# A change to a kernel

A Trainium2 kernel in Tile for eight cores. Each change is traced through the code before it is run; then its result is given, and at the end why.

## The inputs

From the reference program:

~~~python
kernel_name = 'mk_seq_postln_d1_jaxref_r8_890d24'
~~~

The reference program's inputs, by name, type and shape, before any split over the cores:

~~~text
L0_attn_hidden_states: bfloat16 [8, 256, 256]
L0_attn_Wq: bfloat16 [3072, 256]
L0_attn_Wkva: bfloat16 [128, 256]
L0_attn_kv_a_norm_weight: bfloat16 [64]
L0_attn_Wkvb: bfloat16 [4096, 64]
L0_attn_Wo: bfloat16 [256, 2048]
L0_attn_cos: bfloat16 [1, 64]
L0_attn_sin: bfloat16 [1, 64]
L0_ffn_w_gate: bfloat16 [1024, 256]
L0_ffn_w_up: bfloat16 [1024, 256]
L0_ffn_w_down: bfloat16 [256, 1024]
~~~

## The kernel

This version passes the check below.

~~~python
import contextlib
from concourse import mybir
from concourse.kernels.custom_comms.operand import DstId, remote_transfer
from concourse.libnrt import (
    PhysicalAddress,
    get_dma_mask_from_physical,
    logical_to_physical_core_id,
)
BF = mybir.dt.bfloat16
F32 = mybir.dt.float32
ALU = mybir.AluOpType
ACT = mybir.ActivationFunctionType
AX = mybir.AxisListType
SCALE = 192.0 ** -0.5
RMS_EPS = 1e-6
LN_EPS = 1e-5
P = 128
NEG = -1e30
GROUPS = [list(range(8))]
LAST = [range(1, 4), range(4, 8)]
ORDER = """
eq1:A m3:P6 s10:P7 x10:D em3:A m2:P1 em2:A s00:P0 e10b:A e10a:A q3:P6 m5:P1 x00:D m4:P2 eq3:D q2:P3 e00a:A
em4:A em5:D s11:P6 s13:P7 eq2:A m6:P1 x11:D x13:D e00b:A em6:A s01:P3 x01:D q4:P0 q5:P1 m7:P2 e11b:A p00a:P4
eq4:D p10a:P5 e11a:A p00b:P e13a:A e01b:A s12:P0 eq5:D ep00:D x12:D p10b:P s02:P1 e01a:A x02:D em7:A p01a:P4
p01b:P p11a:P2 e13b:A e12a:A e12b:A e02a:A ep01:D s14:P3 p11b:P ep10:D a00:P7 q7:P6 a01:P4 e02b:A q6:P5
r00:D s15:P0 eq7:A ep11:D x14:D r01:D p12a:P1 p02a:P6 p13a:P2 n00:D p12b:P x15:D p13b:P ep12:D t00:P7 n01:D
eq6:A s03:P5 e14b:A e14a:A x03:D e15b:A e15a:A N1:P3 eN1:A et00:D e03a:A p02b:P ep13:D s16:P4 e03b:A p14a:P0
p14b:P ep02:D p15a:P1 t01:P7 N2:P3 N3:P2 ep14:D a02:P6 p03a:P0 p03b:P eN2:A x16:D a11:P5 et01:A p15b:P r02:D
ep03:D s17:P3 n02:D eN3:A e16a:A a03:P0 N0:P7 ep15:D t02:P6 r03:D x17:D e16b:A a10:P2 p16a:P1 eN0:A n03:D
p16b:P r10:D et02:A a12:P4 r12:D r11:D o00:P7 t03:P0 o01:P e17a:A o02:P p17a:P6 e17b:A n10:D ep16:A et03:D
o03:P n11:D o04:P p17b:P t11:P1 n12:D ep17:A t10:P5 bna0:D a1h6:P4 et10:A aga0:D r1h6:D et11:A vea0:D pwa0:G
a1h7:P6 t12:P0 o10:P5 et12:A o11:P n1h6:D r1h7:D n1h7:D t1h6:P6 t1h7:P0 tsa0:D o12:P et1h6:D xt0:P7 et1h7:D
lt1:A o13:P o14:P ext0:D bna1:D y0i:P0 aga1:D vea1:D gu00:P7 pwa1:G si00:A gu01:P6 g00:D si01:A gu02:P1
tsa1:D si02:A gu03:P4 si03:A xt1:P5 g01:D d00:P d01:P g02:D ext1:A d02:P gu10:P5 g03:D d03:P gu12:P4 si10:A
bnb0:D agb0:D gu11:P1 si12:A si11:A gu13:P6 g10:D veb0:D g12:D pwb0:G g11:D y1i:P5 si13:A lt2:A d10:P
 d11:P g13:D d12:P d13:P bnb1:D agb1:D mine0:D sq:A rc:D mine1:D
"""
def root_route(arm):
    rank = arm.logical % 8
    root = logical_to_physical_core_id(arm.logical - rank, arm.node_id_4, trn_type="TRN2")
    return rank, root, get_dma_mask_from_physical(arm.pa.phys, root)
def root_arrivals(arm, ranks):
    root = logical_to_physical_core_id(arm.logical, arm.node_id_4, trn_type="TRN2")
    total = 0
    for r in ranks:
        peer = logical_to_physical_core_id(arm.logical + r, arm.node_id_4, trn_type="TRN2")
        total += bin(get_dma_mask_from_physical(peer, root)).count("1")
    return total
def input_shard_spec():
    return {"L0_attn_hidden_states": (("core_a", "core_b", "hbm"), None, None)}
def kernel(tc, ins, outs):
    nc = tc.nc
    out = outs[0]
    x = ins["L0_attn_hidden_states"]
    wq = ins["L0_attn_Wq"]
    wkva = ins["L0_attn_Wkva"]
    wnorm = ins["L0_attn_kv_a_norm_weight"]
    wkvb = ins["L0_attn_Wkvb"]
    wo = ins["L0_attn_Wo"]
    cos = ins["L0_attn_cos"]
    sin = ins["L0_attn_sin"]
    wg = ins["L0_ffn_w_gate"]
    wu = ins["L0_ffn_w_up"]
    wd = ins["L0_ffn_w_down"]
    with (
        tc.sbuf_pool(name="const", bufs=1) as cp,
    ):
        x2 = x.rearrange("b t d -> (b t) d")
        tiny = cp.tile([P, 1], F32, name="tiny")
        nc.vector.memset(tiny[:], 0.0)
        nc.scalar.activation(out=tiny[:], in_=tiny[:], func=ACT.Exp)
        wkva_n = cp.tile([P, 256], BF, name="wkva_n")
        nc.sync.dma_start(out=wkva_n[:], in_=wkva[:, :])
        xT = cp.tile([P, 2, 256], BF, name="xT")
        nc.scalar.dma_start_transpose(out=xT[:], in_=x2)
        csc = cp.tile([64, 2], BF, name="csc")
        nc.gpsimd.dma_start(out=csc[:, 0:1], in_=cos.rearrange("o d -> d o"))
        nc.gpsimd.dma_start(out=csc[:, 1:2], in_=sin.rearrange("o d -> d o"))
        ident = cp.tile([P, P], BF, name="ident")
        nc.gpsimd.memset(ident[:], 1.0)
        nc.gpsimd.affine_select(
            out=ident[:], in_=ident[:], pattern=[[1, P]], compare_op=ALU.is_equal,
            fill=0.0, base=0, channel_multiplier=-1)
        wn = cp.tile([P, 64], BF, name="wn")
        nc.gpsimd.dma_start(out=wn[:], in_=wnorm.rearrange("(o d) -> o d", o=1).to_broadcast([P, 64]))
        wkvb_r = wkvb.rearrange("(h t d) l -> d h t l", h=16, t=2)
        wq_r = wq.rearrange("(h e) c -> e h c", h=16)
        wk = [cp.tile([P, 8, 64], BF, name=f"wk{i}") for i in range(2)]
        wqn = [cp.tile([P, 4, 256], BF, name=f"wqn{i}") for i in range(4)]
        wqp = [cp.tile([P, 4, 256], BF, name=f"wqp{i}") for i in range(2)]
        wq_pp = wq.rearrange("(p t e) c -> t e p c", t=2, e=192)
        def load_pe(eng, i, lo, hi):
            if hi - lo == 1:
                eng.dma_start(out=wqp[i][:, lo, :], in_=wq_pp[:, P:192, 4 * i + lo, :])
            else:
                for t in range(2):
                    eng.dma_start(out=wqp[i][t * 64:(t + 1) * 64, lo:hi, :], in_=wq_pp[t, P:192, 4 * i + lo:4 * i + hi, :])
        nc.sync.dma_start(out=wk[0][:, 0:4, :], in_=wkvb_r[:, 0:4, 0, :])
        nc.sync.dma_start(out=wqn[0][:], in_=wq_r[0:P, 0:4, :])
        load_pe(nc.sync, 0, 0, 1)
        load_pe(nc.sync, 0, 1, 2)
        nc.scalar.dma_start(out=wk[0][:, 4:8, :], in_=wkvb_r[:, 4:8, 0, :])
        nc.scalar.dma_start(out=wqn[1][:], in_=wq_r[0:P, 4:8, :])
        load_pe(nc.sync, 0, 2, 4)
        nc.sync.dma_start(out=wk[1][:], in_=wkvb_r[:, 8:16, 0, :])
        load_pe(nc.sync, 1, 0, 4)
        for i in (2, 3):
            nc.sync.dma_start(out=wqn[i][:], in_=wq_r[0:P, i * 4:(i + 1) * 4, :])
        xn = cp.tile([P, 2, 256], BF, name="xn")
        nc.sync.dma_start(out=xn[:], in_=x2.rearrange("(b p) d -> p b d", p=P))
        wv = cp.tile([P, 16, 64], BF, name="wv")
        nc.sync.dma_start(out=wv[:], in_=wkvb_r[:, :, 1, :])
        woT = cp.tile([P, 16, 256], BF, name="woT")
        wgT = cp.tile([P, 2, 1024], BF, name="wgT")
        wuT = cp.tile([P, 2, 1024], BF, name="wuT")
        wdT = cp.tile([P, 8, 256], BF, name="wdT")
        nc.sync.dma_start_transpose(out=woT[:], in_=wo[:, :])
        nc.sync.dma_start_transpose(out=wgT[:], in_=wg[:, :])
        nc.sync.dma_start_transpose(out=wuT[:], in_=wu[:, :])
        nc.sync.dma_start_transpose(out=wdT[:], in_=wd[:, :])
        sh = cp.tile([64, 2, 32], BF, name="sh")
        nc.gpsimd.memset(sh[:, 0, :], 1.0)
        nc.gpsimd.memset(sh[:, 1, :], -1.0)
        nc.gpsimd.affine_select(
            out=sh[:, 0, :], in_=sh[:, 0, :], pattern=[[1, 32]],
            compare_op=ALU.is_equal, fill=0.0, base=32, channel_multiplier=-1)
        nc.gpsimd.affine_select(
            out=sh[:, 1, :], in_=sh[:, 1, :], pattern=[[1, 32]],
            compare_op=ALU.is_equal, fill=0.0, base=0, channel_multiplier=-1)
        nhalf = cp.tile([P, 2], F32, name="nhalf")
        nc.gpsimd.memset(nhalf[:], -0.5)
        eps_t = cp.tile([P, 1], F32, name="eps_t")
        nc.gpsimd.memset(eps_t[:], LN_EPS)
        kn = cp.tile([P, 2, 66], BF, name="kn")
        nc.gpsimd.memset(kn[:, :, 64:65], 1.0)
        cmask = cp.tile([P, 4, P], BF, name="cmask")
        nc.gpsimd.memset(cmask[:], 0.0)
        nc.gpsimd.affine_select(
            out=cmask[:], in_=cmask[:], pattern=[[0, 4], [-1, P]],
            compare_op=ALU.is_ge, fill=NEG, base=0, channel_multiplier=1)
        every = [cp.tile([P, 8, 256], BF, name=f"every{b}") for b in range(2)]
        AT = cp.tile([P, 8, 2, P], BF, name="AT")
        N = cp.tile([P, 8, 256], BF, name="N")
        qT = [cp.tile([P, 2, 256], BF, name=f"qT{p}") for p in range(8)]
        mine = [cp.tile([P, 256], BF, name=f"mine{b}") for b in range(2)]
        kT = cp.tile([P, 256], BF, name="kT")
        warm_in = cp.tile([P, 512], BF, name="warm_in")
        nc.vector.memset(warm_in[:], 0.0)
        with contextlib.ExitStack() as stack:
            stack.enter_context(tc.manual_schedule(engines={
                mybir.EngineType.PE, mybir.EngineType.Activation, mybir.EngineType.DVE, mybir.EngineType.Pool}))
            banks = [stack.enter_context(tc.psum_pool(name=f"bank{i}", bufs=1)) for i in range(8)]
            def psum(i, shape, dtype, name):
                return banks[i].tile(shape, dtype, tag=f"bank{i}", name=name)
            def sb(shape, dtype, name):
                return cp.tile(shape, dtype, name=name)
            def copy(eng, out, in_):
                (nc.scalar.copy if eng == "A" else nc.vector.tensor_copy)(out=out, in_=in_)
            def warm(tile_, n):
                for _ in range(n):
                    nc.tensor.matmul(tile_[:], lhsT=warm_in[:, 0:P], rhs=warm_in[:], start=True, stop=True)
            V = {}
            def pe_m(bank, p):
                m_ps = psum(bank, [P, 2, 2, 2, 64], F32, "m_ps")
                for c in range(2):
                    cl = slice(c * P, (c + 1) * P)
                    nc.tensor.matmul(m_ps[:, c, :, 0, :], lhsT=wqp[p // 4][:, p % 4, cl], rhs=ident[:], start=True, stop=True)
                    for t in range(2):
                        h = 2 * p + t
                        nc.tensor.matmul(m_ps[:, c, t, 1, :], lhsT=wqn[h // 4][:, h % 4, cl],
                                         rhs=wk[h // 8][:, h % 8, :], start=True, stop=True)
                V["m", p] = m_ps
            def ev_m(eng, p):
                M = V["M", p] = sb([P, 2, 2, P], BF, f"M{p}")
                copy(eng, M[:].rearrange("p a b c -> p (a b c)"), V["m", p][:].rearrange("p a b c d -> p (a b c d)"))
            def pe_q(bank, p):
                q_ps = V["q", p] = psum(bank, [P, 2, 256], F32, "q_ps")
                for t in range(2):
                    for c in range(2):
                        nc.tensor.matmul(q_ps[:, t, :], lhsT=V["M", p][:, c, t, :], rhs=xT[:, c, :],
                                         start=(c == 0), stop=(c == 1))
            def ev_q(eng, p):
                copy(eng, qT[p][:].rearrange("p a b -> p (a b)"), V["q", p][:].rearrange("p a b -> p (a b)"))
            def pe_s0(bank, g):
                s_ps = V["s0", g] = psum(bank, [P, 4, P], F32, "s0_ps")
                for t in range(4):
                    nc.tensor.matmul(s_ps[:, t, :], lhsT=qT[2 * g + t // 2][:, t % 2, 0:P], rhs=kT[:, 0:P],
                                     start=(t == 0), stop=False)
                nc.tensor.matmul(s_ps[:].rearrange("p a b -> p (a b)"), lhsT=ident[:],
                                 rhs=cmask[:].rearrange("p a b -> p (a b)"), start=False, stop=True)
            def pe_s1(bank, p):
                s_ps = V["s1", p] = psum(bank, [P, 2, 256], F32, "s1_ps")
                for t in range(2):
                    nc.tensor.matmul(s_ps[:, t, :], lhsT=qT[p][:, t, P:256], rhs=kT[:], start=(t == 0), stop=False)
                nc.tensor.matmul(s_ps[:, :, P:256], lhsT=ident[:], rhs=cmask[:, 0:2, :], start=False, stop=True)
            def dve_max(blk, i):
                n = 2 if blk else 4
                nmx = V["nmx", blk, i] = sb([P, n], F32, f"nmx{blk}_{i}")
                nc.vector.tensor_reduce(out=nmx[:], in_=V[f"s{blk}", i][:], axis=AX.X, op=ALU.max, negate=True)
                V["pr", blk, i] = sb([P, n, (blk + 1) * P], BF, f"pr{blk}_{i}")
            def act_exp(blk, i, half):
                n = 1 if blk else 2
                for t in range(half * n, half * n + n):
                    nc.scalar.activation(out=V["pr", blk, i][:, t, :], in_=V[f"s{blk}", i][:, t, :], func=ACT.Exp,
                                         bias=V["nmx", blk, i][:, t:t + 1])
            def pe_pt(bank, blk, i, half):
                if half == 0:
                    V["pt", blk, i] = psum(bank, [P, 4, P], BF, "pt_ps")
                pr = V["pr", blk, i][:].rearrange("p t k -> p (t k)")
                for k in (2 * half, 2 * half + 1):
                    nc.tensor.transpose(V["pt", blk, i][:, k, :], pr[:, k * P:(k + 1) * P], ident[:])
            def ev_pt(eng, blk, i):
                pT = V["pT", blk, i] = sb([P, 4, P], BF, f"pT{blk}_{i}")
                copy(eng, pT[:].rearrange("p a b -> p (a b)"), V["pt", blk, i][:].rearrange("p a b -> p (a b)"))
            def heads(tag):
                if tag[1] == "h":
                    return 1, int(tag[2]), 1
                return int(tag[0]), 2 * int(tag[1]), 2
            def pe_a(bank, tag):
                blk, p0, np_ = heads(tag)
                a_ps = V["a", tag] = psum(bank, [P, 2 * np_, 65], F32, "a_ps")
                for t in range(2 * np_):
                    if blk:
                        for j in range(2):
                            nc.tensor.matmul(a_ps[:, t, :], lhsT=V["pT", 1, p0 + t // 2][:, 2 * (t % 2) + j, :],
                                             rhs=kn[:, j, 0:65], start=(j == 0), stop=(j == 1))
                    else:
                        nc.tensor.matmul(a_ps[:, t, :], lhsT=V["pT", 0, p0 // 2][:, t, :], rhs=kn[:, 0, 0:65],
                                         start=True, stop=True)
            def dve_r(tag):
                r = V["r", tag] = sb([P, 2 * heads(tag)[2]], F32, f"r{tag}")
                nc.vector.reciprocal(out=r[:], in_=V["a", tag][:, :, 64])
            def dve_n(tag):
                n = 2 * heads(tag)[2]
                An = V["An", tag] = sb([P, n, 64], BF, f"An{tag}")
                nc.vector.tensor_tensor(out=An[:], in0=V["a", tag][:, :, 0:64],
                                        in1=V["r", tag][:].unsqueeze(2).to_broadcast([P, n, 64]), op=ALU.mult)
            def pe_t(bank, tag):
                n = heads(tag)[2]
                t_ps = V["t", tag] = psum(bank, [P, n, P], BF, "t_ps")
                for i in range(n):
                    nc.tensor.transpose(t_ps[:, i, :], V["An", tag][:, 2 * i:2 * i + 2, :].rearrange("p a b -> p (a b)"), ident[:])
            def ev_t(eng, tag):
                blk, p0, n = heads(tag)
                copy(eng, AT[:, p0:p0 + n, blk, :], V["t", tag][:])
            def pe_N(bank, i):
                n_ps = V["n", i] = psum(bank, [P, 2, 256], F32, "n_ps")
                for pp in range(2):
                    for t in range(2):
                        h = 4 * i + 2 * pp + t
                        nc.tensor.matmul(n_ps[t * 64:(t + 1) * 64, pp, :], lhsT=wv[:, h, :], rhs=woT[:, h, :],
                                         start=True, stop=True)
            def ev_N(eng, i):
                copy(eng, N[:, 2 * i:2 * i + 2, :].rearrange("p a b -> p (a b)"), V["n", i][:].rearrange("p a b -> p (a b)"))
            def pe_o(bank, b, k):
                if k == 0:
                    V["o", b] = psum(bank, [P, 256], F32, "o_ps")
                    nc.tensor.matmul(V["o", b][:], lhsT=ident[:], rhs=xn[:, b, :], start=True, stop=False)
                lo, hi = [(0, 2), (2, 4), (4, 6), (6, 7), (7, 8)][k]
                for p in range(lo, hi):
                    nc.tensor.matmul(V["o", b][:], lhsT=AT[:, p, b, :], rhs=N[:, p, :], start=False, stop=(p == 7))
            def ln_ps(w, b):
                return V["o" if w == "a" else "y", b][:]
            def dve_bn(w, b):
                st = V["st", w, b] = sb([P, 6], F32, f"st{w}{b}")
                nc.vector.bn_stats(out=st[:], in_=ln_ps(w, b))
            def dve_ag(w, b):
                mv = V["mv", w, b] = sb([P, 2], F32, f"mv{w}{b}")
                nc.vector.bn_aggr(out=mv[:], in_=V["st", w, b][:])
            def dve_ve(w, b):
                ve = V["ve", w, b] = sb([P, 1], F32, f"ve{w}{b}")
                nc.vector.tensor_scalar(out=ve[:], in0=V["mv", w, b][:, 1:2], scalar1=LN_EPS, scalar2=None, op0=ALU.add)
            def pool_pw(w, b):
                rstd = V["rstd", w, b] = sb([P, 1], F32, f"rstd{w}{b}")
                V["pw", w, b] = nc.gpsimd.tensor_tensor(out=rstd[:], in0=V["ve", w, b][:], in1=nhalf[:, 0:1], op=ALU.pow)
            def dve_scale(w, b, dst):
                nc.vector.tensor_scalar(out=dst[:], in0=ln_ps(w, b), scalar1=V["mv", w, b][:, 0:1],
                                        scalar2=V["rstd", w, b][:], op0=ALU.subtract, op1=ALU.mult)
            def dve_x1(b):
                V["x1", b] = sb([P, 256], BF, f"x1_{b}")
                dve_scale("a", b, V["x1", b])
            def act_sq():
                sd = V["sd"] = sb([P, 1], F32, "sd")
                nc.scalar.activation(out=sd[:], in_=V["mv", "b", 1][:, 1:2], func=ACT.Sqrt, bias=eps_t[:])
            def dve_rc():
                V["rstd", "b", 1] = sb([P, 1], F32, "rstdb1")
                nc.vector.reciprocal(out=V["rstd", "b", 1][:], in_=V["sd"][:])
            def act_load(func, name):
                nc.scalar.activation(out=sb([P, 1], F32, name)[:], in_=tiny[:], func=func)
            def pe_xt(bank, b):
                xt_ps = V["xt", b] = psum(bank, [P, 2, P], BF, "xt_ps")
                for c in range(2):
                    nc.tensor.transpose(xt_ps[:, c, :], V["x1", b][:, c * P:(c + 1) * P], ident[:])
            def ev_xt(eng, b):
                x1T = V["x1T", b] = sb([P, 2, P], BF, f"x1T{b}")
                copy(eng, x1T[:], V["xt", b][:])
                V["gT", b] = sb([P, 8, P], BF, f"gT{b}")
            def pe_y(bank, b):
                V["y", b] = psum(bank, [P, 256], F32, "y_ps")
                nc.tensor.matmul(V["y", b][:], lhsT=ident[:], rhs=V["x1", b][:], start=True, stop=False)
            def pe_gu(bank, b, k2):
                gu = V["gu", b, k2] = psum(bank, [P, 2, 2, P], F32, "gu")
                for i, w in enumerate((wgT, wuT)):
                    for kk in range(2):
                        k = 2 * k2 + kk
                        for c in range(2):
                            nc.tensor.matmul(gu[:, i, kk, :], lhsT=w[:, c, k * P:(k + 1) * P], rhs=V["x1T", b][:, c, :],
                                             start=(c == 0), stop=(c == 1))
            def act_silu(b, k2):
                th = V["th", b, k2] = sb([P, 2, P], F32, f"th{b}_{k2}")
                nc.scalar.activation(out=th[:], in_=V["gu", b, k2][:, 0, :, :], func=ACT.Silu)
            def dve_g(b, k2):
                nc.vector.tensor_tensor(out=V["gT", b][:, 2 * k2:2 * k2 + 2, :], in0=V["gu", b, k2][:, 1, :, :],
                                        in1=V["th", b, k2][:], op=ALU.mult)
            def pe_d(b, k2):
                for k in (2 * k2, 2 * k2 + 1):
                    nc.tensor.matmul(V["y", b][:], lhsT=V["gT", b][:, k, :], rhs=wdT[:, k, :], start=False, stop=(k == 7))
            warm_ps = psum(0, [P, 512], F32, "warm_ps")
            warm(warm_ps, 4)
            wT_ps = psum(1, [P, 2, P], BF, "wT_ps")
            for c in range(2):
                nc.tensor.transpose(wT_ps[:, c, :], wkva_n[:, c * P:(c + 1) * P], ident[:])
            wkvaT = sb([P, 2, P], BF, "wkvaT")
            nc.vector.tensor_copy(out=wkvaT[:], in_=wT_ps[:])
            csf = sb([64, 2], F32, "csf")
            nc.vector.tensor_copy(out=csf[:], in_=csc[:])
            rsin = sb([64, 64], BF, "rsin")
            nc.vector.tensor_scalar(out=rsin[:], in0=sh[:].rearrange("p a b -> p (a b)"), scalar1=csf[:, 1:2], scalar2=None, op0=ALU.mult)
            Rm = sb([64, 64], BF, "Rm")
            nc.vector.scalar_tensor_tensor(out=Rm[:], in0=ident[0:64, 0:64], scalar=csf[:, 0:1], in1=rsin[:],
                                           op0=ALU.mult, op1=ALU.add)
            warm(warm_ps, 2)
            ckv = psum(2, [P, 2, 64], F32, "ckv")
            for b in range(2):
                for c in range(2):
                    nc.tensor.matmul(ckv[:, b, :], lhsT=xT[:, c, b * P:(b + 1) * P], rhs=wkvaT[:, c, 0:64],
                                     start=(c == 0), stop=(c == 1))
            ss = sb([P, 2], F32, "ss")
            for b in range(2):
                nc.scalar.activation(out=sb([P, 64], F32, f"sqj{b}")[:], in_=ckv[:, b, :], func=ACT.Square, scale=0.125,
                                     accum_out=ss[:, b:b + 1])
            nc.vector.tensor_scalar(out=ss[:], in0=ss[:], scalar1=RMS_EPS, scalar2=None, op0=ALU.add)
            rs = sb([P, 2], F32, "rs")
            nc.gpsimd.tensor_tensor(out=rs[:], in0=ss[:], in1=nhalf[:], op=ALU.pow)
            for b in range(2):
                nc.gpsimd.memset(every[b][:], 0.0)
            pe_ps = psum(3, [64, 256], F32, "pe_ps")
            for c in range(2):
                nc.tensor.matmul(pe_ps[:], lhsT=wkvaT[:, c, 64:128], rhs=xT[:, c, :], start=(c == 0), stop=(c == 1))
            peT = sb([64, 256], BF, "peT")
            nc.scalar.copy(out=peT[:], in_=pe_ps[:])
            g_ps = psum(1, [64, 64], F32, "g_ps")
            nc.tensor.matmul(g_ps[:], lhsT=Rm[:], rhs=Rm[:], start=True, stop=True)
            G = sb([64, 64], BF, "G")
            nc.vector.tensor_copy(out=G[:], in_=g_ps[:])
            pe_m(4, 0)
            ev_m("A", 0)
            pe_m(5, 1)
            ev_m("A", 1)
            kT_ps = psum(7, [P, 2, P], F32, "kT_ps")
            nc.tensor.matmul(kT_ps[0:64, :, :].rearrange("p a b -> p (a b)"), lhsT=G[:], rhs=peT[:], start=True, stop=True)
            pe_q(6, 0)
            ev_q("A", 0)
            for b in range(2):
                nc.vector.scalar_tensor_tensor(out=kn[:, b, 0:64], in0=ckv[:, b, :], scalar=rs[:, b:b + 1],
                                               in1=wn[:], op0=ALU.mult, op1=ALU.mult)
            for b in range(2):
                nc.tensor.matmul(kT_ps[64:128, b, :], lhsT=kn[:, b, 0:64], rhs=ident[:], start=True, stop=True)
            nc.vector.tensor_scalar(out=kT[:], in0=kT_ps[:].rearrange("p a b -> p (a b)"), scalar1=SCALE, scalar2=None, op0=ALU.mult)
            pe_q(0, 1)
            LN = {"bn": dve_bn, "ag": dve_ag, "ve": dve_ve, "pw": pool_pw}
            ONE = {"lt1": lambda: act_load(ACT.Silu, "lt1"), "lt2": lambda: act_load(ACT.Sqrt, "lt2"), "sq": act_sq, "rc": dve_rc,
                   "mine0": lambda: dve_scale("b", 0, mine[0]), "mine1": lambda: dve_scale("b", 1, mine[1])}
            for token in ORDER.split():
                name, where = token.split(":")
                eng, bank = where[0], int(where[1:] or -1)
                d = [int(ch) for ch in name if ch.isdigit()]
                if name in ONE:
                    ONE[name]()
                elif name[:2] in LN and name[2] in "ab":
                    LN[name[:2]](name[2], d[0])
                elif name[:3] == "tsa":
                    dve_x1(d[0])
                elif name[:3] == "ext":
                    ev_xt(eng, d[0])
                elif name[:2] == "xt":
                    pe_xt(bank, d[0])
                elif name[:2] == "gu":
                    pe_gu(bank, *d)
                elif name[:2] == "si":
                    act_silu(*d)
                elif name[:2] == "em":
                    ev_m(eng, d[0])
                elif name[:2] == "eq":
                    ev_q(eng, d[0])
                elif name[:2] == "eN":
                    ev_N(eng, d[0])
                elif name[:2] == "ep":
                    ev_pt(eng, *d)
                elif name[:2] == "et":
                    ev_t(eng, name[2:])
                elif name[0] == "e":
                    act_exp(*d, "ab".index(name[-1]))
                elif name[0] == "m":
                    pe_m(bank, d[0])
                elif name[0] == "q":
                    pe_q(bank, d[0])
                elif name[0] == "s":
                    (pe_s1 if d[0] else pe_s0)(bank, d[1])
                elif name[0] == "x":
                    dve_max(*d)
                elif name[0] == "p":
                    pe_pt(bank, *d, "ab".index(name[-1]))
                elif name[0] == "a":
                    pe_a(bank, name[1:])
                elif name[0] == "r":
                    dve_r(name[1:])
                elif name[0] == "n":
                    dve_n(name[1:])
                elif name[0] == "t":
                    pe_t(bank, name[1:])
                elif name[0] == "N":
                    pe_N(bank, d[0])
                elif name[0] == "o":
                    pe_o(bank, *d)
                elif name[0] == "y":
                    pe_y(bank, d[0])
                elif name[0] == "g":
                    dve_g(*d)
                elif name[0] == "d":
                    pe_d(*d)
                else:
                    raise ValueError(token)
            pw = V["pw", "a", 1]
            tc.hold_ready_signals(GROUPS, pw.ins if hasattr(pw, "ins") else pw)
        with tc.collective(replica_groups=GROUPS, shared_outs=[every[0][:], every[1][:]], sems=3) as cc:
            for arm in tc.SwitchCoreId([mybir.EngineType.Pool], n=256):
                rank, root, mask = root_route(arm)
                if rank == 0:
                    cc.wait_entry_barrier(synchronizes=[every[0][:], every[1][:]])
                    cc.wait_inc(cc.sems[0], root_arrivals(arm, range(1, 8)), acquire=[every[0][:]])
                else:
                    pa = PhysicalAddress.from_phys(root)
                    for b in range(2):
                        cc.remote_dma_fused([remote_transfer(
                            dst_ids=[DstId(rid=pa.rid, pnc=pa.pnc)],
                            dma_engine_mask=mask,
                            remote_sem=cc.sems[0 if b == 0 else 1 if rank in LAST[0] else 2].sem,
                            src=mine[b][:],
                            dst=every[b][:, rank, :],
                        )])
            for i, ranks in enumerate(LAST):
                for arm in tc.SwitchCoreId([mybir.EngineType.Pool], n=256):
                    if arm.logical % 8 == 0:
                        cc.wait_inc(cc.sems[1 + i], root_arrivals(arm, ranks),
                                    acquire=[every[1][:, ranks[0]:ranks[-1] + 1, :]])
        rows = [out[:, b * P:(b + 1) * P, :].rearrange("r p d -> p r d") for b in range(2)]
        with tc.manual_schedule(engines={mybir.EngineType.SP}):
            for b in range(2):
                nc.sync.dma_start(out=rows[b][:, 0, :], in_=mine[b][:])
            nc.sync.dma_start(out=rows[0][:, 1:8, :], in_=every[0][:, 1:8, :])
            for ranks in LAST:
                nc.sync.dma_start(out=rows[1][:, ranks[0]:ranks[-1] + 1, :], in_=every[1][:, ranks[0]:ranks[-1] + 1, :])
~~~

## The check

Each version is built for the chip and then run in the instruction-level simulator with its race detector on. The run must end, and the outputs must be finite and agree with the reference within bounds. A version can fail by a data race, a semaphore race, a deadlock, NaN or inf, wrong values, a read of memory that it has not written, or a refusal by the build. The simulator fills memory that was never written with NaN and refuses most reads of bytes that still belong to an earlier tile. Tile gives a tile its slot at its first write; tiles of one tag take their slots in the order in which the code first writes them, while other ready work may be reordered; a deadlock over slots is found when the kernel is built. The race detector takes semaphore waits and drains, with what follows from them, as order. Queue order serves between TensorE's matmuls and transposes, except in the row-tile case below; on another engine it does not order a compute instruction's write after an earlier compute instruction's read, whatever the distance. It also counts as data races, when nothing orders them, two engines on one PSUM bank and 32-partition quadrant, reads included; two matmuls from different row tiles of one tiling mode into one bank and quadrant; and two Pool instructions in which different Q7 cores both read or both write the same 16 partitions, the cores being counted from each operand's start partition. A wait on an engine's compute instruction covers its earlier compute instructions. Most reads of SBUF or PSUM bytes last written under another tensor's name are refused, padding included.

## Change 1, to the kernel above

~~~diff
--- before.py
+++ after.py
@@ -19,21 +19,23 @@
 GROUPS = [list(range(8))]
 LAST = [range(1, 4), range(4, 8)]
 ORDER = """
-eq1:A m3:P6 s10:P7 x10:D em3:A m2:P1 em2:A s00:P0 e10b:A e10a:A q3:P6 m5:P1 x00:D m4:P2 eq3:D q2:P3 e00a:A
-em4:A em5:D s11:P6 s13:P7 eq2:A m6:P1 x11:D x13:D e00b:A em6:A s01:P3 x01:D q4:P0 q5:P1 m7:P2 e11b:A p00a:P4
-eq4:D p10a:P5 e11a:A p00b:P e13a:A e01b:A s12:P0 eq5:D ep00:D x12:D p10b:P s02:P1 e01a:A x02:D em7:A p01a:P4
-p01b:P p11a:P2 e13b:A e12a:A e12b:A e02a:A ep01:D s14:P3 p11b:P ep10:D a00:P7 q7:P6 a01:P4 e02b:A q6:P5
-r00:D s15:P0 eq7:A ep11:D x14:D r01:D p12a:P1 p02a:P6 p13a:P2 n00:D p12b:P x15:D p13b:P ep12:D t00:P7 n01:D
-eq6:A s03:P5 e14b:A e14a:A x03:D e15b:A e15a:A N1:P3 eN1:A et00:D e03a:A p02b:P ep13:D s16:P4 e03b:A p14a:P0
-p14b:P ep02:D p15a:P1 t01:P7 N2:P3 N3:P2 ep14:D a02:P6 p03a:P0 p03b:P eN2:A x16:D a11:P5 et01:A p15b:P r02:D
-ep03:D s17:P3 n02:D eN3:A e16a:A a03:P0 N0:P7 ep15:D t02:P6 r03:D x17:D e16b:A a10:P2 p16a:P1 eN0:A n03:D
-p16b:P r10:D et02:A a12:P4 r12:D r11:D o00:P7 t03:P0 o01:P e17a:A o02:P p17a:P6 e17b:A n10:D ep16:A et03:D
-o03:P n11:D o04:P p17b:P t11:P1 n12:D ep17:A t10:P5 bna0:D a1h6:P4 et10:A aga0:D r1h6:D et11:A vea0:D pwa0:G
-a1h7:P6 t12:P0 o10:P5 et12:A o11:P n1h6:D r1h7:D n1h7:D t1h6:P6 t1h7:P0 tsa0:D o12:P et1h6:D xt0:P7 et1h7:D
-lt1:A o13:P o14:P ext0:D bna1:D y0i:P0 aga1:D vea1:D gu00:P7 pwa1:G si00:A gu01:P6 g00:D si01:A gu02:P1
-tsa1:D si02:A gu03:P4 si03:A xt1:P5 g01:D d00:P d01:P g02:D ext1:A d02:P gu10:P5 g03:D d03:P gu12:P4 si10:A
-bnb0:D agb0:D gu11:P1 si12:A si11:A gu13:P6 g10:D veb0:D g12:D pwb0:G g11:D y1i:P5 si13:A lt2:A d10:P
- d11:P g13:D d12:P d13:P bnb1:D agb1:D mine0:D sq:A rc:D mine1:D
+csf:D ck:P0 sqB:A rsn:D sqA:A w1:P1 Rm:D ss:D pws:G m0:P2 gg:P1 eG:D pe:P3 m1:P1 em0:A knn:D q0:P2 epe:A
+kTp:P3 em1:A kTk:P ekT:D q1:P1 eq0:A m3:P2 s10:P3 eq1:A m2:P0 s11:P1 x10:D x11:D em3:A s00:P4 q3:P2 em2:A
+e10b:A q2:P0 e10a:A x00:D e11a:A m5:P3 eq3:D m4:P5 e11b:A m7:P1 e00b:A e00a:A em4:A s13:P2 m6:P6 p00a:P4
+em6:A eq2:D s01:P0 em5:A p00b:P p10a:P5 em7:D x13:D e13b:A x01:D ep00:D p10b:P e01a:A s12:P6 q5:P3 a00:P4
+q6:P1 p01a:P7 e01b:A x12:D e12a:A eq5:D p01b:P ep10:D q7:P0 s15:P3 e13a:A eq6:A r00:D p11a:P5 ep01:D e12b:A
+p12a:P7 a01:P1 eq7:A n00:D x15:D r01:D s16:P2 e15a:A p12b:P x16:D ep12:D q4:P6 s03:P0 e15b:A N0:P3 eq4:A
+p11b:P n01:D e16a:A t01:P1 x03:D e16b:A s02:P6 p15a:P2 et01:D eN0:A t00:P1 p13a:P7 p15b:P ep11:D x02:D
+e03b:A s14:P5 p13b:P e03a:A s17:P3 ep15:D et00:D x14:D p03a:P0 e02a:A p03b:P N3:P1 o00:P2 e02b:A p02a:P4
+e14a:A ep03:D p02b:P e14b:A a03:P0 N1:P6 ep13:D N2:P5 ep02:D a02:P4 a10:P7 x17:D eN3:A eN1:A r02:D r03:D
+eN2:A p14a:P1 n02:D p14b:P n03:D a11:P6 ep14:A o01:P t02:P5 e17a:A r10:D p16a:P4 t03:P0 r11:D a12:P1 et02:D
+n11:D r12:D n10:D et03:A p16b:P o02:P o03:P e17b:A o04:P p17a:P0 n12:D ep16:A bna0:D p17b:P t10:P7 et10:D
+t11:P3 a1h6:P4 ep17:A a1h7:P0 aga0:D t12:P7 o10:P1 r1h6:D et11:A vea0:D n1h6:D o11:P et12:A t1h6:P7 pwa0:G
+r1h7:D n1h7:D lt1:A t1h7:P0 tsa0:D et1h6:D o12:P xt0:P2 et1h7:D o13:P ext0:D o14:P y0i:P0 bna1:D gu00:P2
+aga1:D gu01:P7 vea1:D gu02:P4 gu03:P3 si00:A pwa1:G g00:D tsa1:D xt1:P1 si01:A si02:A si03:A g01:D g02:D
+d00:P ext1:A g03:D d01:P d02:P gu10:P1 d03:P gu11:P3 si10:A gu12:P4 gu13:P7 y1i:P2 si11:A bnb0:D g10:D d10:P
+si12:A si13:A lt2:A agb0:D veb0:D g11:D pwb0:G d11:P g12:D d12:P g13:D d13:P mine0:D bnb1:D agb1:D sq:A rc:D
+mine1:D
 """
 def root_route(arm):
     rank = arm.logical % 8
@@ -96,8 +98,9 @@
                 for t in range(2):
                     eng.dma_start(out=wqp[i][t * 64:(t + 1) * 64, lo:hi, :], in_=wq_pp[t, P:192, 4 * i + lo:4 * i + hi, :])
         nc.sync.dma_start(out=wk[0][:, 0:4, :], in_=wkvb_r[:, 0:4, 0, :])
-        nc.sync.dma_start(out=wqn[0][:], in_=wq_r[0:P, 0:4, :])
+        nc.sync.dma_start(out=wqn[0][:, 0:2, :], in_=wq_r[0:P, 0:2, :])
         load_pe(nc.sync, 0, 0, 1)
+        nc.sync.dma_start(out=wqn[0][:, 2:4, :], in_=wq_r[0:P, 2:4, :])
         load_pe(nc.sync, 0, 1, 2)
         nc.scalar.dma_start(out=wk[0][:, 4:8, :], in_=wkvb_r[:, 4:8, 0, :])
         nc.scalar.dma_start(out=wqn[1][:], in_=wq_r[0:P, 4:8, :])
@@ -322,61 +325,75 @@
                 nc.tensor.transpose(wT_ps[:, c, :], wkva_n[:, c * P:(c + 1) * P], ident[:])
             wkvaT = sb([P, 2, P], BF, "wkvaT")
             nc.vector.tensor_copy(out=wkvaT[:], in_=wT_ps[:])
+            warm(warm_ps, 1)
+            def pe_ck(bank):
+                ckv = V["ckv"] = psum(bank, [P, 2, 64], F32, "ckv")
+                for b in range(2):
+                    for c in range(2):
+                        nc.tensor.matmul(ckv[:, b, :], lhsT=xT[:, c, b * P:(b + 1) * P], rhs=wkvaT[:, c, 0:64],
+                                         start=(c == 0), stop=(c == 1))
+            ss = sb([P, 2], F32, "ss")
+            rs = sb([P, 2], F32, "rs")
             csf = sb([64, 2], F32, "csf")
-            nc.vector.tensor_copy(out=csf[:], in_=csc[:])
             rsin = sb([64, 64], BF, "rsin")
-            nc.vector.tensor_scalar(out=rsin[:], in0=sh[:].rearrange("p a b -> p (a b)"), scalar1=csf[:, 1:2], scalar2=None, op0=ALU.mult)
             Rm = sb([64, 64], BF, "Rm")
-            nc.vector.scalar_tensor_tensor(out=Rm[:], in0=ident[0:64, 0:64], scalar=csf[:, 0:1], in1=rsin[:],
-                                           op0=ALU.mult, op1=ALU.add)
-            warm(warm_ps, 2)
-            ckv = psum(2, [P, 2, 64], F32, "ckv")
-            for b in range(2):
+            G = sb([64, 64], BF, "G")
+            peT = sb([64, 256], BF, "peT")
+            def act_sq_ck(b):
+                nc.scalar.activation(out=sb([P, 64], F32, f"sqj{b}")[:], in_=V["ckv"][:, b, :], func=ACT.Square, scale=0.125,
+                                     accum_out=ss[:, b:b + 1])
+            def dve_ss():
+                nc.vector.tensor_scalar(out=ss[:], in0=ss[:], scalar1=RMS_EPS, scalar2=None, op0=ALU.add)
+            def pool_rs():
+                nc.gpsimd.tensor_tensor(out=rs[:], in0=ss[:], in1=nhalf[:], op=ALU.pow)
+                for b in range(2):
+                    nc.gpsimd.memset(every[b][:], 0.0)
+            def dve_kn():
+                for b in range(2):
+                    nc.vector.scalar_tensor_tensor(out=kn[:, b, 0:64], in0=V["ckv"][:, b, :], scalar=rs[:, b:b + 1],
+                                                   in1=wn[:], op0=ALU.mult, op1=ALU.mult)
+            def dve_csf():
+                nc.vector.tensor_copy(out=csf[:], in_=csc[:])
+            def dve_rsin():
+                nc.vector.tensor_scalar(out=rsin[:], in0=sh[:].rearrange("p a b -> p (a b)"), scalar1=csf[:, 1:2],
+                                        scalar2=None, op0=ALU.mult)
+            def dve_Rm():
+                nc.vector.scalar_tensor_tensor(out=Rm[:], in0=ident[0:64, 0:64], scalar=csf[:, 0:1], in1=rsin[:],
+                                               op0=ALU.mult, op1=ALU.add)
+            def pe_G(bank):
+                V["G"] = psum(bank, [64, 64], F32, "g_ps")
+                nc.tensor.matmul(V["G"][:], lhsT=Rm[:], rhs=Rm[:], start=True, stop=True)
+            def pe_pe(bank):
+                V["pe"] = psum(bank, [64, 256], F32, "pe_ps")
                 for c in range(2):
-                    nc.tensor.matmul(ckv[:, b, :], lhsT=xT[:, c, b * P:(b + 1) * P], rhs=wkvaT[:, c, 0:64],
-                                     start=(c == 0), stop=(c == 1))
-            ss = sb([P, 2], F32, "ss")
-            for b in range(2):
-                nc.scalar.activation(out=sb([P, 64], F32, f"sqj{b}")[:], in_=ckv[:, b, :], func=ACT.Square, scale=0.125,
-                                     accum_out=ss[:, b:b + 1])
-            nc.vector.tensor_scalar(out=ss[:], in0=ss[:], scalar1=RMS_EPS, scalar2=None, op0=ALU.add)
-            rs = sb([P, 2], F32, "rs")
-            nc.gpsimd.tensor_tensor(out=rs[:], in0=ss[:], in1=nhalf[:], op=ALU.pow)
-            for b in range(2):
-                nc.gpsimd.memset(every[b][:], 0.0)
-            pe_ps = psum(3, [64, 256], F32, "pe_ps")
-            for c in range(2):
-                nc.tensor.matmul(pe_ps[:], lhsT=wkvaT[:, c, 64:128], rhs=xT[:, c, :], start=(c == 0), stop=(c == 1))
-            peT = sb([64, 256], BF, "peT")
-            nc.scalar.copy(out=peT[:], in_=pe_ps[:])
-            g_ps = psum(1, [64, 64], F32, "g_ps")
-            nc.tensor.matmul(g_ps[:], lhsT=Rm[:], rhs=Rm[:], start=True, stop=True)
-            G = sb([64, 64], BF, "G")
-            nc.vector.tensor_copy(out=G[:], in_=g_ps[:])
-            pe_m(4, 0)
-            ev_m("A", 0)
-            pe_m(5, 1)
-            ev_m("A", 1)
-            kT_ps = psum(7, [P, 2, P], F32, "kT_ps")
-            nc.tensor.matmul(kT_ps[0:64, :, :].rearrange("p a b -> p (a b)"), lhsT=G[:], rhs=peT[:], start=True, stop=True)
-            pe_q(6, 0)
-            ev_q("A", 0)
-            for b in range(2):
-                nc.vector.scalar_tensor_tensor(out=kn[:, b, 0:64], in0=ckv[:, b, :], scalar=rs[:, b:b + 1],
-                                               in1=wn[:], op0=ALU.mult, op1=ALU.mult)
-            for b in range(2):
-                nc.tensor.matmul(kT_ps[64:128, b, :], lhsT=kn[:, b, 0:64], rhs=ident[:], start=True, stop=True)
-            nc.vector.tensor_scalar(out=kT[:], in0=kT_ps[:].rearrange("p a b -> p (a b)"), scalar1=SCALE, scalar2=None, op0=ALU.mult)
-            pe_q(0, 1)
+                    nc.tensor.matmul(V["pe"][:], lhsT=wkvaT[:, c, 64:128], rhs=xT[:, c, :], start=(c == 0), stop=(c == 1))
+            def pe_kt_pe(bank):
+                V["kT"] = psum(bank, [P, 2, P], F32, "kT_ps")
+                nc.tensor.matmul(V["kT"][0:64, :, :].rearrange("p a b -> p (a b)"), lhsT=G[:], rhs=peT[:], start=True, stop=True)
+            def pe_kt_lora():
+                for b in range(2):
+                    nc.tensor.matmul(V["kT"][64:128, b, :], lhsT=kn[:, b, 0:64], rhs=ident[:], start=True, stop=True)
+            def dve_kt():
+                nc.vector.tensor_scalar(out=kT[:], in0=V["kT"][:].rearrange("p a b -> p (a b)"), scalar1=SCALE, scalar2=None, op0=ALU.mult)
             LN = {"bn": dve_bn, "ag": dve_ag, "ve": dve_ve, "pw": pool_pw}
-            ONE = {"lt1": lambda: act_load(ACT.Silu, "lt1"), "lt2": lambda: act_load(ACT.Sqrt, "lt2"), "sq": act_sq, "rc": dve_rc,
+            ONE = {"sqA": lambda: act_sq_ck(0), "sqB": lambda: act_sq_ck(1), "ss": dve_ss, "pws": pool_rs, "csf": dve_csf,
+                   "rsn": dve_rsin, "Rm": dve_Rm, "knn": dve_kn, "kTk": pe_kt_lora, "ekT": dve_kt,
+                   "lt1": lambda: act_load(ACT.Silu, "lt1"), "lt2": lambda: act_load(ACT.Sqrt, "lt2"), "sq": act_sq, "rc": dve_rc,
                    "mine0": lambda: dve_scale("b", 0, mine[0]), "mine1": lambda: dve_scale("b", 1, mine[1])}
+            OPEN = {"ck": pe_ck, "gg": pe_G, "pe": pe_pe, "kTp": pe_kt_pe,
+                    "w1": lambda bank: warm(psum(bank, [P, 512], F32, "warm_ps"), 1)}
             for token in ORDER.split():
                 name, where = token.split(":")
                 eng, bank = where[0], int(where[1:] or -1)
                 d = [int(ch) for ch in name if ch.isdigit()]
                 if name in ONE:
                     ONE[name]()
+                elif name in OPEN:
+                    OPEN[name](bank)
+                elif name == "eG":
+                    copy(eng, G[:], V["G"][:])
+                elif name == "epe":
+                    copy(eng, peT[:], V["pe"][:])
                 elif name[:2] in LN and name[2] in "ab":
                     LN[name[:2]](name[2], d[0])
                 elif name[:3] == "tsa":
~~~

### Trace

1. The diff, hunk by hunk.
 - `ORDER`: rewritten. It now holds the former prelude as tokens (`csf ck sqB rsn sqA w1 Rm ss pws m0 gg eG pe m1 em0 knn q0 epe kTp em1 kTk ekT q1 eq0`) and new bank numbers for all later PE tokens. It touches PSUM tags bank0 to bank7.
 - Loads: `wqn[0]` comes in two DMAs, columns 0:2 and 2:4 of dim 1, with `load_pe(nc.sync, 0, 0, 1)` between them.
 - Prelude: the inline code becomes functions. `warm(warm_ps, 1)` replaces `warm(warm_ps, 2)`, and `w1` opens one more warm tile in bank 1. The SBUF tiles `ss, rs, csf, rsin, Rm, G, peT` keep their shapes.
 - Dispatch: `OPEN`, `eG` and `epe` branches are added, and `ONE` is enlarged.

2. Token parsing. Could a new name fall into an old branch? `ss`, `sqA`, `sqB`, `pws`, `rsn`, `knn`, `kTk`, `ekT` are keys of `ONE`, which is tested first. `pe`, `gg`, `ck`, `kTp`, `w1` are in `OPEN`, tested second, and `eG` and `epe` come before `name[:2] == "ep"`. `kTk:P` gives bank -1, but `ONE[name]()` ignores it. `m0` and `q0` reach `pe_m` and `pe_q`. No name goes astray.

3. Split load. `m0` reads heads 0 and 1, so `wqn[0][:, 0:2]`. `m1` reads heads 2 and 3, from the second DMA. The union 0:2 and 2:4 is the full tile, and source and destination shapes agree at [128, 2, 256]. Tile makes the semaphores. Nothing is left unwritten.

4. Prelude producers. `csf` precedes `rsn`, then `Rm`, `gg`, `eG`. `ck` precedes `sqB` and `sqA`, which write `ss[:, 1:2]` and `ss[:, 0:1]`; then come `ss`, `pws`, `knn`. `pe` precedes `epe`. `kTp` reads `G` and `peT`, and both `eG` and `epe` stand before it. `kTk` reads `kn` after `knn`, and `ekT` follows both. `eq0` precedes `s10`, and `eq1` precedes `s11` and `s00`. Every read has an earlier writer.

5. Legality of moved operands. `pool_rs` touches only SBUF (`ss`, `nhalf`, `rs`, `every`). `dve_kn` has one PSUM tensor input. `Rm` has `ident[0:64]` and `rsin`, both starting at partition 0, so the different-quadrant hang of the Trainium skill's VectorE page has no case. The accumulator output goes to SBUF. Legal throughout.

6. Banks with `bufs=1`: could a tile open before the last reader of its predecessor, making a cycle? Walk each chain, with the last reader in brackets.
 - Bank 0: warm, ck [knn], m2 [em2], q2 [eq2], s01 [e01b], q7 [eq7], s03 [e03a], p03 [ep03], a03 [n03], t03 [et03], p17 [ep17], a1h7 [n1h7], t1h7 [et1h7], y0i. Each bracket stands before the next opening; among the tightest is `ep17:A a1h7:P0`.
 - Bank 1: wT, w1, gg [eG], m1 [em1], q1 [eq1], s11 [e11b], m7 [em7], q6 [eq6], a01 [n01], t01 [et01], t00 [et00], N3 [eN3], p14 [ep14], a12 [n12], o10 [tsa1], xt1 [ext1], gu10. `e11b:A m7:P1` and `tsa1:D xt1:P1` are adjacent in the right order.
 - Bank 2: m0 [em0], q0 [eq0], m3 [em3], q3 [eq3], s13 [e13a], s16 [e16b], p15 [ep15], o00 [tsa0], xt0 [ext0], gu00 [g00], y1i. In order.
 - Bank 3: pe [epe], kTp [ekT], s10 [e10a], q5 [eq5], s15 [e15b], N0 [eN0], s17 [e17b], t11 [et11], gu03 [g03], gu11. In order.

7. The other four chains.
 - Bank 4: s00 [e00a], p00 [ep00], a00 [n00], p02 [ep02], a02 [n02], p16 [ep16], a1h6 [n1h6], gu02 [g02], gu12.
 - Bank 5: m4 [em4], p10 [ep10], p11 [ep11], s14 [e14b], N2 [eN2], t02.
 - Bank 6: m6 [em6], s12 [e12b], q4 [eq4], s02 [e02b], N1 [eN1], a11.
 - Bank 7: p01 [ep01], p12 [ep12], p13 [ep13], a10 [n10], t10 [et10], t12 [et12], t1h6 [et1h6], gu01 [g01], gu13.
 All brackets precede the next opening. With every data producer also earlier in the list, the list itself is a valid order for all engines, and no deadlock follows.

8. Later data dependences, sampled where the order moved most.
 - `s03` needs `qT` 6 and 7: `eq6` and `eq7` come before it. `s02` and `s14` need `qT` 4 and 5: `eq4` and `eq5` come before.
 - `p01a e01b ... p01b`: half b follows its exp. `p12b` follows `e12b`; `p13a` follows `e13a`.
 - `a12` reads `pT` 14 and 15: `ep14:A` and `ep15:D` are earlier. `a10` reads 10 and 11, after `ep10` and `ep11`.
 - `o00` reads `AT` pairs 0 and 1 and `N` 0:2: `et00` and `eN0` precede. `o01`: `et01`, `eN1`. `o02`: `et02`, `eN2`. `o03`, `o04`: `et03`, `eN3`. `o12`: `et12`. `o13`, `o14`: `et1h6`, `et1h7`.
 - `d00` follows `y0i` and `g00`; `gu10` follows `ext1`; `y1i` follows `tsa1`; `mine1` follows `rc`.
 - Counts: eight `m`, eight `q`, twelve `s`, twelve `x`, 24 exp halves, 24 `p` halves, twelve `ep`, four `N`, eight `gu`, eight `si`, `g` and `d`. None is missing.

9. PSUM written bits. Do two open groups share a bank? Each bank holds one tile at a time. `o0x` (bank 2), `o1x` (bank 1), `y0` (bank 0) and `y1` (bank 2) accumulate alone in theirs. In `kT`, `kTp` writes partitions 0 to 63 and `kTk` writes 64 to 127. The skill's PSUM page makes the zero region bank × quadrant, so the halves do not disturb each other. The two `kTk` matmuls each finish in one instruction, and clearing bits leaves data in place.

10. Is `w1` then `gg` in bank 1 a row-tile conflict? `w1` contracts 128 rows and `gg` 64 rows starting at row 0. The rows overlap and they are different tiling modes, so this is not "different row tiles of one tiling mode". The skill's TensorE page has matmuls complete in program order, and `m0` stands between them. `gg` then overwrites with `start=True`. The unread `w1` tile leaves no value behind that anyone reads.

11. Bank collisions between engines. `sqA` and `sqB` on ACT and `knn` on DVE both read bank 0, but `knn` needs `rs`, which needs `ss`, which needs both squares. Exps need `nmx` from the max on the same bank. `g` needs `th` from `silu` on the same bank. Data dependence orders every such pair, and Tile also tracks banks.

12. ScalarE functions: all exps precede `lt1` (Silu), and `si13` precedes `lt2` (Sqrt) and `sq`. The tail still defines `V["pw", "a", 1]` through `pwa1`. `every` is still cleared by Pool in `pws`, before the collective.

13. Weighing. No fault was found. The riskiest new access is the bank 1 handover from `w1` to `gg`, which PE queue order and the overlapping rows close. Next is `kTp` reusing bank 3, closed by `epe:A kTp:P3`. The forecast is a pass, the remaining doubt being a slip in the long token list.

Verdict before the run: it passes the check (chance of passing: 90 in 100).

### Result

The version passed the check.

## Why change 1 passed

A near version deadlocked:

~~~text
concourse.bass_interp.DeadlockException: Deadlock detected!
Tile ckv_223 (needed by I-224, InstMatmult from kernel.py::332) is waiting for a slot of tag 'bank0' of pool 'bank0' (bufs=1); all of that tag's slots are held by warm_ps_205.
If the tiles on a line above must be live at the same time, raise bufs= for their tag or give some of them another tag.
Core 0, ins I-225, InstMatmult from kernel.py::332 deadlocked waiting for instruction I-224, InstMatmult from kernel.py::332 to start in instruction I-225
Core 0, ins I-226, InstMatmult from kernel.py::332 deadlocked waiting for instruction I-225, InstMatmult from kernel.py::332 to start in instruction I-226
[cut]
~~~

From that version to this one:

~~~diff
--- before.py
+++ after.py
@@ -20,20 +20,21 @@
 LAST = [range(1, 4), range(4, 8)]
 ORDER = """
-ck:P0 csf:D sqB:A sqA:A rsn:D Rm:D ss:D pws:G w1:P m0:P1 pe:P2 em0:A gg:P3 m1:P4 epe:A q0:P1 knn:D eG:D
-kTp:P3 kTk:P em1:A q1:P4 ekT:D eq0:A eq1:A m3:P1 s10:P3 m2:P0 em3:A x10:D s00:P4 em2:A x00:D q3:P1 q2:P0
-e10a:A eq3:D p10a:P2 e10b:A m5:P3 e00b:A e00a:A em5:A eq2:D s11:P5 m6:P1 p00a:P4 x11:D p10b:P ep10:D s12:P0
-x12:D m4:P3 p00b:P em6:A ep00:D s01:P2 x01:D q5:P1 m7:P4 e11b:A em4:A e11a:A eq5:D e12b:A a00:P5 s13:P3
-em7:A r00:D e01a:A x13:D q4:P6 q7:P4 p11a:P1 e01b:A eq4:D e12a:A p11b:P s15:P7 p01a:P0 n00:D p01b:P e13a:A
-q6:P5 ep11:D e13b:A eq7:A s02:P3 p12a:P4 x15:D ep01:D eq6:A e15b:A p12b:P p13a:P0 s03:P5 x02:D e15a:A t00:P1
-a01:P7 ep12:D x03:D e02a:A e02b:A N1:P6 p13b:P p02a:P4 r01:D e03a:A et00:D N2:P2 n01:D p02b:P ep13:D s14:P1
-p15a:P7 ep02:D p03a:P3 N0:P0 e03b:A eN1:A p15b:P a02:P4 p03b:P eN2:A s16:P6 a10:P5 N3:P2 x14:D ep15:D r02:D
-eN0:A ep03:D e14a:A e14b:A a03:P0 o00:P3 x16:D r03:D t01:P7 s17:P1 n02:D n03:D eN3:A e16a:A t02:P4 et01:D
-p14a:P2 p14b:P e16b:A t03:P0 x17:D et02:A et03:A e17a:A a11:P7 o01:P o02:P r10:D r11:D ep14:D p16a:P4 o03:P
-p16b:P e17b:A ep16:A o04:P p17a:P2 n11:D a12:P7 p17b:P n10:D t10:P5 bna0:D ep17:A et10:A t11:P1 r12:D aga0:D
-n12:D a1h6:P4 a1h7:P2 r1h6:D et11:A vea0:D t12:P7 o10:P5 pwa0:G et12:A n1h6:D r1h7:D t1h6:P1 o11:P n1h7:D
-t1h7:P2 o12:P tsa0:D et1h6:D et1h7:D xt0:P3 o13:P o14:P ext0:D y0i:P2 gu00:P3 bna1:D aga1:D vea1:D lt1:A
-si00:A gu01:P1 si01:A pwa1:G gu02:P7 g00:D gu03:P4 si02:A tsa1:D g01:D g02:D si03:A xt1:P5 ext1:D d00:P
-d01:P g03:D d02:P gu10:P5 d03:P bnb0:D gu11:P4 si10:A gu12:P7 si11:A g10:D gu13:P5 agb0:D si12:A y1i:P1
-veb0:D si13:A g11:D lt2:A d10:P g12:D pwb0:G d11:P g13:D d12:P mine0:D d13:P bnb1:D agb1:D sq:A rc:D mine1:D
+csf:D ck:P0 sqB:A rsn:D sqA:A w1:P1 Rm:D ss:D pws:G m0:P2 gg:P1 eG:D pe:P3 m1:P1 em0:A knn:D q0:P2 epe:A
+kTp:P3 em1:A kTk:P ekT:D q1:P1 eq0:A m3:P2 s10:P3 eq1:A m2:P0 s11:P1 x10:D x11:D em3:A s00:P4 q3:P2 em2:A
+e10b:A q2:P0 e10a:A x00:D e11a:A m5:P3 eq3:D m4:P5 e11b:A m7:P1 e00b:A e00a:A em4:A s13:P2 m6:P6 p00a:P4
+em6:A eq2:D s01:P0 em5:A p00b:P p10a:P5 em7:D x13:D e13b:A x01:D ep00:D p10b:P e01a:A s12:P6 q5:P3 a00:P4
+q6:P1 p01a:P7 e01b:A x12:D e12a:A eq5:D p01b:P ep10:D q7:P0 s15:P3 e13a:A eq6:A r00:D p11a:P5 ep01:D e12b:A
+p12a:P7 a01:P1 eq7:A n00:D x15:D r01:D s16:P2 e15a:A p12b:P x16:D ep12:D q4:P6 s03:P0 e15b:A N0:P3 eq4:A
+p11b:P n01:D e16a:A t01:P1 x03:D e16b:A s02:P6 p15a:P2 et01:D eN0:A t00:P1 p13a:P7 p15b:P ep11:D x02:D
+e03b:A s14:P5 p13b:P e03a:A s17:P3 ep15:D et00:D x14:D p03a:P0 e02a:A p03b:P N3:P1 o00:P2 e02b:A p02a:P4
+e14a:A ep03:D p02b:P e14b:A a03:P0 N1:P6 ep13:D N2:P5 ep02:D a02:P4 a10:P7 x17:D eN3:A eN1:A r02:D r03:D
+eN2:A p14a:P1 n02:D p14b:P n03:D a11:P6 ep14:A o01:P t02:P5 e17a:A r10:D p16a:P4 t03:P0 r11:D a12:P1 et02:D
+n11:D r12:D n10:D et03:A p16b:P o02:P o03:P e17b:A o04:P p17a:P0 n12:D ep16:A bna0:D p17b:P t10:P7 et10:D
+t11:P3 a1h6:P4 ep17:A a1h7:P0 aga0:D t12:P7 o10:P1 r1h6:D et11:A vea0:D n1h6:D o11:P et12:A t1h6:P7 pwa0:G
+r1h7:D n1h7:D lt1:A t1h7:P0 tsa0:D et1h6:D o12:P xt0:P2 et1h7:D o13:P ext0:D o14:P y0i:P0 bna1:D gu00:P2
+aga1:D gu01:P7 vea1:D gu02:P4 gu03:P3 si00:A pwa1:G g00:D tsa1:D xt1:P1 si01:A si02:A si03:A g01:D g02:D
+d00:P ext1:A g03:D d01:P d02:P gu10:P1 d03:P gu11:P3 si10:A gu12:P4 gu13:P7 y1i:P2 si11:A bnb0:D g10:D d10:P
+si12:A si13:A lt2:A agb0:D veb0:D g11:D pwb0:G d11:P g12:D d12:P g13:D d13:P mine0:D bnb1:D agb1:D sq:A rc:D
+mine1:D
 """
 def root_route(arm):
@@ -378,8 +379,8 @@
             ONE = {"sqA": lambda: act_sq_ck(0), "sqB": lambda: act_sq_ck(1), "ss": dve_ss, "pws": pool_rs, "csf": dve_csf,
                    "rsn": dve_rsin, "Rm": dve_Rm, "knn": dve_kn, "kTk": pe_kt_lora, "ekT": dve_kt,
-                   "w1": lambda: warm(warm_ps, 1),
                    "lt1": lambda: act_load(ACT.Silu, "lt1"), "lt2": lambda: act_load(ACT.Sqrt, "lt2"), "sq": act_sq, "rc": dve_rc,
                    "mine0": lambda: dve_scale("b", 0, mine[0]), "mine1": lambda: dve_scale("b", 1, mine[1])}
-            OPEN = {"ck": pe_ck, "gg": pe_G, "pe": pe_pe, "kTp": pe_kt_pe}
+            OPEN = {"ck": pe_ck, "gg": pe_G, "pe": pe_pe, "kTp": pe_kt_pe,
+                    "w1": lambda bank: warm(psum(bank, [P, 512], F32, "warm_ps"), 1)}
             for token in ORDER.split():
                 name, where = token.split(":")
~~~

The place most easily broken is the hand-over of single-slot PSUM banks in the new prelude. Each `bank{i}` pool has `bufs=1`, so a tile gets its slot only once every access to the previous tile of that tag can finish.

The passing version ends its use of `warm_ps` with `warm(warm_ps, 1)` before the token loop. `ck:P0` then opens `ckv` in bank 0, and the later warm matmul comes from `"w1": lambda bank: warm(psum(bank, [P, 512], F32, "warm_ps"), 1)`, which at `w1:P1` opens a tile of its own in bank 1, after the reader of `wT_ps` and before `gg:P1`.

The near version had `"w1": lambda: warm(warm_ps, 1)` with `ck:P0` ahead of `w1:P`. The scheduled PE order puts the `ckv` matmul first. It waits for bank 0, which `warm_ps` holds until a warm matmul queued behind it on the same engine: a cycle. The message names it: `ckv_223` is "waiting for a slot of tag 'bank0'" with "all of that tag's slots are held by warm_ps_205". The rule comes from the message and the check's slot statement. The build stops there, so nothing reaches a chip.

The trace in hindsight. The forecast was right. Steps 6 and 7 decided it: they walk each bank's tiles against their last readers, and step 6 lists "Bank 1: wT, w1, gg [eG]", the separate warm tile that the near version lacked. Step 13 ranks that bank 1 hand-over as riskiest, though by PE order rather than by the slot.

Three statements of the trace are false, none of them decisive. Step 6 leaves `m5` out of bank 3's chain: `m5:P3` opens between `s10` and `q5`, and the chain still holds because `e10a:A` stands before `m5:P3` and `em5:A` before `q5:P3`. Step 1 gives new bank numbers to all later PE tokens, but some keep theirs, `a1h6:P4`, `y0i:P0` and `gu12:P4` among them. Step 8 has `s14` need `qT` 4 and 5; `pe_s1` reads `qT[4]` alone for it. Step 10 holds, as `w1:P1 Rm:D ss:D pws:G m0:P2 gg:P1` shows for `m0`, and step 8's counts are right.

The pass settles the doubt about a slip in the token list.

To carry over. When a prelude with single-slot PSUM tags is turned into reorderable tokens, check for each tag that every use of the old tile, late warm-up matmuls included, is issued before the next tile's first write on that engine.
